# A change to a kernel

A Trainium2 kernel in raw Bass. Each change is traced through the code before it is run; then its result is given, and at the end why.

## The inputs

From the reference program:

~~~python
kernel_name = 'mk_decoder_postln_d2_seqx_r4_07c817'
~~~

The reference program's inputs, by name, type and shape:

~~~text
x: float32 [16, 256, 256]
ctx_1024: float32 [16, 256, 256]
L0_attn_wq: float32 [256, 64]
L0_attn_bq: float32 [64]
L0_attn_wqc: float32 [64, 128]
L0_attn_bqc: float32 [128]
L0_attn_wqr: float32 [256, 128]
L0_attn_bqr: float32 [128]
L0_attn_wkv: float32 [256, 64]
L0_attn_bkv: float32 [64]
L0_attn_wkr: float32 [256, 128]
L0_attn_bkr: float32 [128]
L0_attn_wkc: float32 [64, 128]
L0_attn_bkc: float32 [128]
L0_attn_wv: float32 [64, 256]
L0_attn_bv: float32 [256]
L0_attn_wo: float32 [256, 256]
L0_attn_bo: float32 [256]
L0_xattn_wq: float32 [256, 256]
L0_xattn_wk: float32 [256, 256]
L0_xattn_wv: float32 [256, 256]
L0_xattn_wo: float32 [256, 256]
L0_ffn_w_gate: float32 [1024, 256]
L0_ffn_w_up: float32 [1024, 256]
L0_ffn_w_down: float32 [256, 1024]
L1_attn_norm_scale: float32 [256]
L1_attn_in_w: float32 [512, 256]
L1_attn_in_b: float32 [512]
L1_attn_dw_w: float32 [256, 1, 3]
L1_attn_dw_b: float32 [256]
L1_attn_pw_w: float32 [256, 256]
L1_attn_pw_b: float32 [256]
L1_attn_f_win: float32 [64, 256]
L1_attn_f_wout: float32 [256, 64]
L1_attn_f_logA: float32 [64]
L1_attn_f_B: float32 [64]
L1_attn_f_C: float32 [64]
L1_attn_f_logdt: float32 []
L1_attn_b_win: float32 [64, 256]
L1_attn_b_wout: float32 [256, 64]
L1_attn_b_logA: float32 [64]
L1_attn_b_B: float32 [64]
L1_attn_b_C: float32 [64]
L1_attn_b_logdt: float32 []
L1_attn_out_w: float32 [256, 256]
L1_attn_out_b: float32 [256]
L1_xattn_W_q: float32 [256, 256]
L1_xattn_b_q: float32 [256]
L1_xattn_W_k: float32 [256, 256]
L1_xattn_b_k: float32 [256]
L1_xattn_W_v: float32 [256, 256]
L1_xattn_b_v: float32 [256]
L1_ffn_w1_w: float32 [1024, 256]
L1_ffn_w1_s: float32 [1024]
L1_ffn_w2_w: float32 [1024, 256]
L1_ffn_w2_s: float32 [1024]
L1_ffn_h1_w: float32 [1024, 1024]
L1_ffn_h1_s: float32 [1024]
L1_ffn_h2_w: float32 [1024, 1024]
L1_ffn_h2_s: float32 [1024]
L1_ffn_w3_w: float32 [256, 1024]
L1_ffn_w3_s: float32 [256]
~~~

## The kernel

This version passes the check below. Parts that the changes do not touch are left out, as marked.

~~~python
from contextlib import ExitStack
import numpy as np
import concourse.bass as bass
from concourse import mybir
P = 128
B, S, D = 16, 256, 256
TT = S // P
DT = D // P
H, HD = 16, 16
PAIRS = H // 2
SLOT = P // 2
QUAD = SLOT // HD
# ... lines 13 to 20 left out
BANK = 512
LN_EPS = 1e-5
MASKED = -1e30
# ... lines 24 to 29 left out
AX = mybir.AxisListType
# ... lines 31 to 39 left out
        last = nc.tensor.matmul(out, l, r, start=start and n == 0, stop=stop and n == len(passes) - 1, **kw)
# ... lines 41 to 68 left out
def split_weights(nc, core, name, jobs, lo_used=None):
    with ExitStack() as mem:
        def sb(name_of, shape, dt=F32):
            return mem.enter_context(nc.sbuf_tensor(f"{name}_{name_of}", shape, dt))
# ... lines 73 to 79 left out
        with nc.Block() as block:
# ... lines 81 to 85 left out
            def _(act):
                def sum_lo(u):
                    n, c = units[u]
                    act.wait_ge(lo_done, u + 1)
                    nc.scalar.activation(raw[n][:, c], f32(jobs[n][2][:, c]), ACT.Abs, accum_out=found[:, u:u + 1]).then_inc(summed, 1)
# ... lines 91 to 134 left out
        last = nc.vector.bn_aggr(core.moments[:, t, :], core.stats[:, t, :])
# ... lines 136 to 142 left out
        last = nc.vector.tensor_scalar(outs[t], core.rows[:, t, :], core.moments[:, t, 0:1],
                                       core.rstd[:, t:t + 1], ALU.subtract, ALU.mult)
    return last
def normalize_steps(nc, core, act, rstd_ready, j, outs):
    act.wait_ge(rstd_ready, j + 1)
    for t in range(len(outs)):
        nc.scalar.activation(outs[t], core.rows[:, t, :], ACT.Identity, scale=core.rstd[:, t:t + 1], bias=core.offset[:, t:t + 1])
def rstd_steps(nc, core, pool, mean_ready, rstd_ready, j, tiles, with_offset=False):
    pool.wait_ge(mean_ready, j + 1)
    nc.gpsimd.tensor_tensor(core.shifted[:, 0:tiles], core.moments[:, 0:tiles, 1], core.eps[:, 0:tiles], ALU.add)
# ... lines 153 to 155 left out
    last = nc.gpsimd.tensor_tensor(core.rstd[:, 0:tiles], core.shifted[:, 0:tiles], core.minus_half[:, 0:tiles], ALU.pow)
    if with_offset:
        pool.drain()
        last = nc.gpsimd.tensor_tensor(core.offset[:, 0:tiles], core.minus_mean[:, 0:tiles], core.rstd[:, 0:tiles], ALU.mult)
    last.then_inc(rstd_ready, 1)
def tile_of(core, i, t):
    return core.X[:, i, t * D:(t + 1) * D]
def piped_attention(nc, core, w, ctx_dram, first):
    tag = "latent" if first else "cross"
    ps, ident, ident16, masks = core.ps, core.ident, core.ident16, core.masks
    scale = HD ** -0.5
    QUADS = H // 4
    HALF = PAIRS // 2
    ROWS = 3 * HD
    with ExitStack() as mem:
        def sb(name, shape, dt=F32):
            return mem.enter_context(nc.sbuf_tensor(f"{tag}_{name}", shape, dt))
        def sem(name):
            return core.semaphore(f"{tag}_{name}")
# ... lines 175 to 178 left out
        if first:
# ... lines 180 to 188 left out
        with ExitStack() as staging:
            def raw(name, shape):
                return staging.enter_context(nc.sbuf_tensor(f"{tag}_raw_{name}", shape, F32))
            if first:
# ... lines 193 to 204 left out
            with nc.Block() as block:
                @block.sync
                def _(sp):
# ... lines 208 to 210 left out
                    if first:
# ... lines 212 to 216 left out
                        for b in range(2, B):
                            sp.dma_start(core.X[:, b, :].rearrange("p (t d) -> p t d", d=D), core.x_dram[b].rearrange("(t p) d -> p t d", p=P)).then_inc(core.x_in[b // 2], 16)
# ... lines 219 to 229 left out
                def _(dve):
                    if first:
# ... lines 232 to 237 left out
                if first:
# ... lines 239 to 245 left out
        if first:
# ... lines 247 to 252 left out
        probs = sb("probs", [P, 2, 3, BANK])
# ... lines 254 to 256 left out
        mixed, inv_sum = sb("mixed", [P, TT, H, HD]), sb("inv_sum", [P, TT, H])
        mixed_raw = core.x_plus
        ctx_in = [sem(f"ctx_in{n}") for n in range(2)]
        written = [sem(f"written{n}") for n in range(2)]
        stacked_in = [sem(f"stacked_in{n}") for n in range(2)]
        max_in = [sem(f"max_in{n}") for n in range(2)]
# ... lines 263 to 269 stand in the diff
        rope_raw, rope_biased, exchanged, roped_ready, roped_act = sem("rope_raw"), sem("rope_biased"), sem("exchanged"), sem("roped_ready"), sem("roped_act")
        content_raw, content_act, x_biased = sem("content_raw"), sem("content_act"), sem("x_biased")
        projected, rows_added, mean_ready, rstd_ready = sem("projected"), sem("rows_added"), sem("mean_ready"), sem("rstd_ready")
        ALL = slice(None)
        FIRST_RING, SECOND_RING, OUT_BANK, M0, M1 = 0, 2, 4, 6, 7
        DEEP = 5 if first else 3
        SLOTS = range(-5 if first else -3, B + 2)
        SWAP = [n ^ 4 for n in range(32)]
        def live(i):
            return 0 <= i < B
        ring = {}
        for s in SLOTS:
            for g in range(QUADS):
                for step in ("A", "turn", "B", "C"):
                    if step == "turn":
                        i, half = (s, 1) if g == 0 else (s + 1, 0)
                        if g in (0, 2) and live(i):
                            ring["turn", i, half] = len(ring)
                    elif live(s):
                        ring[step, s, g] = len(ring)
        def halved(b):
            return ps[:, b, :].rearrange("p (a s) -> p a s", s=S)
        def quarters(b):
            return ps[:, b, :].rearrange("p (a s) -> p a s", s=P)
        with nc.Block() as block:
            @block.sync
            def _(sp):
# ... lines 297 to 300 left out
                def write_parts(i):
                    sp.wait_ge(qk_ready, i + 1 if first else 2 * i + 2)
                    for n in range(2):
                        sp.dma_start(split_in[i % 3, :, :, n].rearrange("k a p s -> p (k a) s"), f32(qk[n][:].rearrange("p k a s -> p (k a) s"))).then_inc(written[i % 2], 16)
                def read_parts(i):
# ... lines 306 to 308 left out
                    for a in range(2):
                        base = ROWS * a
                        both = [split_in[i % 3, k, a].rearrange("n (d q) s -> (n d) q s", d=HD) for k in range(2)]
                        for dst, src in ((queries[i % 3][base:base + 2 * HD], both[0]), (queries[i % 3][base + 2 * HD:base + ROWS], both[0][0:HD]),
                                         (keys[i % 3][base:base + HD, :, a, :], both[1][0:HD]), (keys[i % 3][base + HD:base + ROWS, :, a, :], both[1])):
                            sp.dma_start(f32(dst), src).then_inc(stacked_in[i % 2], 16)
                if first:
# ... lines 316 to 324 left out
                for s in SLOTS:
# ... lines 326 to 329 left out
                    if 2 <= s + 4 < B:
                        load_context(s + 4)
            @block.tensor
            def _(pe):
                def query_scores(i, g, step):
                    n = 12 * i + 3 * g + "ABC".index(step)
                    if n >= 2:
                        pe.wait_ge(max_taken, n - 1)
                    if g == 0 and step == "A":
                        pe.wait_ge(stacked_in[i % 2], 128 * (i // 2) + 128)
                    b = FIRST_RING + n % 2
                    q, k = queries[i % 3], keys[i % 3]
                    if step == "C":
                        nc.tensor.matmul(quarters(b), ident16[:], masks[:, 0], start=True, stop=False, skip_group_check=True)
                        for a in range(2):
                            p = 2 * g + a
# ... lines 346 to 353 stand in the diff
                    if n >= 2:
                        pe.wait_ge(ring_used, n - 1)
                    if step == "A" and g in (0, 2):
                        pe.wait_ge(max_in[g // 2], 16 * i + 16)
# ... lines 358 to 372 stand in the diff
                    if n >= 2:
                        pe.wait_ge(ring_used, n - 1)
                    pe.wait_ge(max_split, 2 * i + half + 1)
                    for t in range(TT):
                        last = nc.tensor.transpose(ps[0:2 * 8, SECOND_RING + n % 2, t * P:(t + 1) * P], f32(max_parts[:, half, t].rearrange("p n h -> p (n h)")), ident[:])
# ... lines 378 to 384 stand in the diff
                        pe.wait_ge(evacuated, q - 1)
                    for kt in range(TT):
                        for m in range(4):
                            out = ps[2 * HD * m:2 * HD * (m + 1), OUT_BANK + q % 2, 0:S]
                            v = values[i % 3][:, kt, 4 * g + m, :]
                            if kt == 0:
                                nc.tensor.matmul(out, v, probs[:, q % 2, m // 2, S * (m % 2):S * (m % 2 + 1)], start=True, stop=False, skip_group_check=True)
                            else:
                                last = nc.tensor.matmul(out[:, P:S], v, probs[:, q % 2, 2, P * m:P * (m + 1)], start=False, stop=True, skip_group_check=True)
                    last.then_inc(weighed, 1)
                def turn_state(i):
                    if first:
# ... lines 397 to 405 left out
                    for c in range(DT):
                        for t in range(TT):
                            last = nc.tensor.transpose(halved(M1)[:, c, t * P:(t + 1) * P], core.X[:, i, t * D + c * P:t * D + (c + 1) * P], ident[:])
                    last.then_inc(xT_raw, 1)
                def project_queries(i):
                    pe.wait_ge(xT_ready, i + 1)
                    for m in range(2):
                        for c in range(DT):
                            last = product(nc, halved(M1)[:, m, :], halves(w_q, ALL, c, slice(m * P, (m + 1) * P)), halves(xT, ALL, c), c == 0, c == DT - 1)
                    last.then_inc(q_raw, 1)
                def project_keys(i):
                    pe.wait_ge(cT_ready, i + 1)
                    pe.wait_ge(qk_ready, 2 * i + 1)
                    for m in range(2):
                        for c in range(DT):
                            last = product(nc, halved(M1)[:, m, :], halves(w_k, ALL, c, slice(m * P, (m + 1) * P)), halves(cT, ALL, c), c == 0, c == DT - 1)
# ... lines 422 to 430 left out
                def project_rope(i):
                    pe.wait_ge(xT_ready, i + 1)
                    for n in range(2):
                        for c in range(DT):
                            last = product(nc, halved(M1)[:, n, :], halves(w_rope, ALL, c, n), halves(xT, ALL, c), c == 0, c == DT - 1)
                    last.then_inc(rope_raw, 1)
                def project_content(i):
                    pe.wait_ge(latent_ready, i + 1)
                    pe.wait_ge(rope_biased, min(i + 2, B))
                    if i == B - 1:
                        pe.wait_ge(values_ready, i - 1)
                    for n in range(2):
                        last = product(nc, halved(M1)[:, n, :], halves(w_con, ALL, n), halves(latent[i % 3], ALL), True, True)
                    last.then_inc(content_raw, 1)
                def latent_values(i):
                    pe.wait_ge(content_act, min(i + 2, B))
                    if i == B - 1:
                        pe.wait_ge(values_ready, i)
                    for t in range(TT):
                        last = product(nc, halved(M1)[:, t, :], halves(latent[i % 3], ALL, slice(t * P, (t + 1) * P)), halves(w_val, ALL), True, True)
                    last.then_inc(values_raw, 1)
                def project_values(i):
                    pe.wait_ge(qk_ready, 2 * i + 2)
                    for t in range(TT):
                        for c in range(DT):
                            last = product(nc, halved(M1)[:, t, :], halves(cT, ALL, c, slice(t * P, (t + 1) * P)), halves(w_v, ALL, c), c == 0, c == DT - 1)
                    last.then_inc(values_raw, 1)
                def turn_out(i, t):
                    if t == 0:
                        pe.wait_ge(evacuated, QUADS * i + QUADS)
# ... lines 461 to 464 left out
                    for g in range(QUADS):
                        last = nc.tensor.transpose(quarters(M0)[:, g, :], mixed_raw[:, g, t * P:(t + 1) * P], ident[:])
                    last.then_inc(out_turned, 1)
                def turn_mixed(i):
                    pe.wait_ge(normed, TT * i + TT)
                    for c in range(DT):
                        for t in range(TT):
                            last = nc.tensor.transpose(halved(M0)[:, c, t * P:(t + 1) * P], mixed[:, t].rearrange("p h d -> p (h d)")[:, c * P:(c + 1) * P], ident[:])
                    last.then_inc(mixedT_raw, 1)
                def project_mixed(i):
                    pe.wait_ge(mixedT_ready, i + 1)
                    if first:
                        pe.wait_ge(latent_act, min(i + 7, B))
                    for t in range(TT):
                        for c in range(DT):
                            last = product(nc, halved(M0)[:, t, :], halves(mixedT, ALL, c, slice(t * P, (t + 1) * P)), halves(w_out, ALL, c), c == 0, c == DT - 1)
                    last.then_inc(projected, 1)
                def scores(s, g, step):
                    if live(s + 1):
                        query_scores(s + 1, g, step)
                    if live(s):
                        key_scores(s, g, step)
                for s in SLOTS:
                    scores(s, 0, "A")
# ... lines 489 to 494 left out
                    scores(s, 0, "B")
                    if live(s + 2):
                        (latent_values if first else project_values)(s + 2)
                    scores(s, 0, "C")
                    scores(s, 1, "A")
                    if live(s + DEEP):
                        turn_state(s + DEEP)
                    scores(s, 1, "B")
# ... lines 503 to 532 left out
            def _(act):
                def exponentials(i, g, step):
                    q = QUADS * i + g
                    act.wait_ge(shifted, 12 * i + 3 * g + "ABC".index(step) + 1)
                    if step == "A" and q >= 2:
                        act.wait_ge(weighed, q - 1)
                    nc.scalar.activation(probs[:, q % 2, "ABC".index(step), :], ps[:, SECOND_RING + ring[step, i, g] % 2, :], ACT.Exp, scale=scale).then_inc(ring_used, 1)
                def copy_maxima(i, half):
                    act.wait_ge(turned, 2 * i + half + 1)
                    if i >= 1:
                        act.wait_ge(max_in[half], 16 * i)
                    nc.scalar.copy(maxT[:, half, :], ps[0:2 * 8, SECOND_RING + ring["turn", i, half] % 2, 0:S]).then_inc(ring_used, 1)
                def spread_maxima(i, half):
                    act.wait_ge(ring_used, ring["turn", i, half] + 1)
                    first = 2 * ROWS + 2 * 8 * half
# ... lines 548 to 555 left out
                def state_hi(i):
                    act.wait_ge(xT_raw, i + 1)
                    nc.scalar.copy(xT[0][:], halved(M1)).then_inc(xT_hi, 1)
                def projected_hi(i, n, raw, done):
# ... lines 560 to 562 left out
                    nc.scalar.copy(qk[0][:, n], halved(M1)).then_inc(done, 1)
# ... lines 564 to 575 left out
                def content_gelu(i):
# ... lines 577 to 579 left out
                    for n in range(2):
                        last = nc.scalar.activation(qk_f[:, n, 0, :], halved(M1)[:, n, :], ACT.Gelu, bias=b_con[:, n:n + 1])
# ... lines 582 to 585 left out
                def mixed_hi(i):
                    act.wait_ge(mixedT_raw, i + 1)
                    nc.scalar.copy(mixedT[0][:], halved(M0)).then_inc(mixedT_hi, 1)
                def normalize(i):
                    act.wait_ge(rstd_ready, i + 1)
                    for t in range(TT):
                        n = TT * (i % 2) + t
                        nc.scalar.activation(tile_of(core, i, t), core.rows[:, n, :], ACT.Identity, scale=core.rstd[:, n:n + 1], bias=core.offset[:, n:n + 1])
                if first:
                    act.wait_ge(biases_in, BIASES)
                for s in SLOTS:
                    if live(s):
                        exponentials(s, 0, "A")
                        copy_maxima(s, 1)
                        exponentials(s, 0, "B")
# ... lines 601 to 603 left out
                    if live(s):
                        exponentials(s, 0, "C")
# ... lines 606 to 610 left out
                    if live(s):
                        exponentials(s, 1, "B")
                        exponentials(s, 1, "C")
# ... lines 614 to 616 left out
                    if live(s):
                        exponentials(s, 2, "B")
# ... lines 619 to 622 left out
                    if live(s + DEEP):
                        if first:
# ... lines 625 to 627 left out
                    if live(s):
                        exponentials(s, 2, "C")
# ... lines 630 to 633 left out
                    if live(s):
                        exponentials(s, 3, "B")
                    if not first and live(s + 3):
                        projected_hi(s + 3, 1, k_raw, k_hi)
                    if live(s):
                        exponentials(s, 3, "C")
                    if live(s - 2):
                        normalize(s - 2)
                    if first:
# ... lines 643 to 648 left out
            def _(pool):
# ... lines 650 to 657 left out
                def row_statistics(i):
                    tiles = slice(TT * (i % 2), TT * (i % 2 + 1))
                    pool.wait_ge(mean_ready, i + 1)
                    nc.gpsimd.tensor_tensor(core.shifted[:, tiles], core.moments[:, tiles, 1], core.eps[:, tiles], ALU.add)
# ... lines 662 to 666 left out
                def split_latent(i):
                    pool.wait_ge(latent_act, i + 1)
                    if i >= 3:
                        pool.wait_ge(values_raw, i - 2)
                    nc.gpsimd.tensor_copy(latent[i % 3][0][:], latent_f[:])
                    pool.drain()
                    nc.gpsimd.tensor_tensor(latent[i % 3][1][:], latent_f[:], f32(latent[i % 3][0][:]), ALU.subtract).then_inc(latent_ready, 1)
                def heads_hi(i):
                    pool.wait_ge(content_act, i + 1)
                    pool.wait_ge(roped_act, i + 1)
                    if i >= 1:
                        pool.wait_ge(written[(i - 1) % 2], 32 * ((i - 1) // 2) + 32)
                    nc.gpsimd.tensor_copy(qk[0][:], qk_f[:]).then_inc(q_hi, 1)
                def rotate(i):
                    pool.wait_ge(rope_biased, i + 1)
                    pool.wait_ge(exchanged, i + 1)
                    if i >= 1:
                        pool.wait_ge(roped_act, i)
                    nc.gpsimd.tensor_tensor(roped, biased, rope[:, 0:1, :].to_broadcast([P, 2, S]), ALU.mult)
                    nc.gpsimd.tensor_tensor(turned_by[:], turned_by[:], rope[:, 1:2, :].to_broadcast([P, 2, S]), ALU.mult)
                    pool.drain()
                    nc.gpsimd.tensor_tensor(roped, roped, turned_by[:], ALU.add).then_inc(roped_ready, 1)
                def add_bias(i):
# ... lines 690 to 711 stand in the diff
                    n = 12 * i + 3 * g + "ABC".index(step)
                    dve.wait_ge(scored, n + 1)
                    half, first = g // 2, 4 * (g % 2)
                    if step == "C":
                        out, scores = neg_max[:, half, 0, first:first + 4], quarters(FIRST_RING + n % 2)
# ... lines 717 to 723 stand in the diff
                        dve.wait_ge(turned, 2 * i + half - 1)
                    nc.vector.tensor_copy(max_parts[:, half, :, 0], neg_max[:, half])
                    dve.drain()
                    nc.vector.tensor_sub(max_parts[:, half, :, 1], neg_max[:, half], f32(max_parts[:, half, :, 0])).then_inc(max_split, 1)
                def state_lo(i):
                    dve.wait_ge(xT_hi, i + 1)
                    nc.vector.tensor_sub(xT[1][:], halved(M1), f32(xT[0][:])).then_inc(xT_ready, 1)
                def projected_lo(i, n, done):
                    dve.wait_ge(done, i + 1)
                    nc.vector.tensor_sub(qk[1][:, n], halved(M1), f32(qk[0][:, n])).then_inc(qk_ready, 1)
                def copy_values(i):
                    dve.wait_ge(values_raw, i + 1)
                    out, source = values[i % 3][:, :, :, 0:HD], halved(M1).rearrange("p t (h d) -> p t h d", d=HD)
                    if first:
# ... lines 738 to 755 left out
                def mixed_lo(i):
                    dve.wait_ge(mixedT_hi, i + 1)
                    nc.vector.tensor_sub(mixedT[1][:], halved(M0), f32(mixedT[0][:])).then_inc(mixedT_ready, 1)
                def add_rows(i):
                    tiles = slice(TT * (i % 2), TT * (i % 2 + 1))
                    dve.wait_ge(projected, i + 1)
                    if first:
                        dve.wait_ge(x_biased, i + 1)
                    nc.vector.tensor_add(core.rows[:, tiles], halved(M0), core.X[:, i, :].rearrange("p (t d) -> p t d", d=D)).then_inc(rows_added, 1)
# ... lines 765 to 771 left out
                if first:
                    dve.wait_ge(biases_in, BIASES)
                for s in SLOTS:
# ... lines 775 to 778 left out
                    if live(s + 1):
                        maxima(s + 1, 0, "B")
                    if live(s + 2):
                        copy_values(s + 2)
                    if live(s + 1):
                        maxima(s + 1, 0, "C")
                    if first and live(s + 3):
# ... lines 786 to 790 left out
                    if live(s + 1):
                        maxima(s + 1, 1, "B")
                    if live(s - 1):
                        normalize_out(s - 1, 0)
                    if live(s + 1):
                        maxima(s + 1, 1, "C")
# ... lines 797 to 800 left out
                    if live(s + 1):
                        maxima(s + 1, 2, "B")
                    if not first and live(s + 3):
                        projected_lo(s + 3, 0, q_hi)
                    if live(s + 1):
                        maxima(s + 1, 2, "C")
# ... lines 807 to 809 left out
                    if live(s + 1):
                        maxima(s + 1, 3, "B")
                    if first and live(s + 5):
                        exchange(s + 5)
                    if not first and live(s + 3):
                        projected_lo(s + 3, 1, k_hi)
                    if live(s + 1):
                        maxima(s + 1, 3, "C")
                        split_maxima(s + 1, 1)
def quantized_feed_forward(nc, core, w_gate, w_up, w_down):
    ps = core.ps
    weights = (w_gate, w_up, w_down)
    TILES = B * TT
    with ExitStack() as mem:
        def sb(name, shape, dt=F32):
            return mem.enter_context(nc.sbuf_tensor(f"quant_{name}", shape, dt))
        def sem(name):
            return core.semaphore(f"quant_{name}")
# ... lines 828 to 846 left out
        def wide(b):
# ... lines 848 to 850 left out
        with nc.Block() as block:
# ... lines 852 to 907 left out
            def _(act):
# ... lines 909 to 911 left out
                def gate_tile(n, e, t, i):
# ... lines 913 to 915 left out
                    nc.scalar.activation(gate[:, t, :], wide(GATE_BANK), ACT.Silu, scale=in_scale[:, e, 0, t:t + 1]).then_inc(gated, 1)
                def integers_of_hidden(n, t):
                    act.wait_ge(h_turned, n + 1)
                    nc.scalar.activation(h_qT[:, t].rearrange("p c s -> p (c s)"), wide(HT_BANK), ACT.Copy, bias=-ROUND).then_inc(hT_ready, 1)
# ... lines 920 to 925 left out
                for u in range(6):
                    act.wait_ge(raw_in[u], 16)
                    nc.scalar.activation(flat[u // 2][:, (u % 2) * INNER:(u % 2 + 1) * INNER], raw[:, u, :], ACT.Abs, accum_out=sums[:, u:u + 1]).then_inc(summed, 1)
# ... lines 929 to 945 left out
            def _(pool):
# ... lines 947 to 966 left out
                def round_hidden(n, t):
                    pool.wait_ge(h_measured, n + 1)
                    nc.gpsimd.tensor_scalar(hidden[:, t, :], hidden[:, t, :], h_inv[:, t:t + 1], ROUND, ALU.mult, ALU.add).then_inc(h_rounded, 1)
# ... lines 970 to 989 left out
            def _(dve):
# ... lines 991 to 996 left out
                def hidden_product(n, e, t):
                    dve.wait_ge(gated, n + 1)
                    dve.wait_ge(up_raw, n + 1)
                    nc.vector.scalar_tensor_tensor(hidden[:, t, :], wide(UP_BANK), in_scale[:, e, 1, t:t + 1], gate[:, t, :], ALU.mult, ALU.mult).then_inc(hidden_ready, 1)
# ... lines 1001 to 1009 left out
                def add_row(n, i, e, t):
                    dve.wait_ge(down_raw, n + 1)
                    nc.vector.scalar_tensor_tensor(core.rows[:, TT * e + t, :], ps[:, Y_BANK, 0:D], out_scale[:, t:t + 1],
                                                   tile_of(core, i, t), ALU.mult, ALU.add).then_inc(row_added, 1)
# ... lines 1014 to 1031 left out
                nc.vector.tensor_reduce(w_sum[:], ps[:, Y_BANK, 0:6].rearrange("p (n a) -> p n a", a=2), AX.X, ALU.add).then_inc(row_added, 1)
# ... lines 1033 to 1053 left out
def state_space(nc, core, w):
    ps = core.ps
    RMS_EPS, SMALL_A = 1e-6, 1e-6
    with ExitStack() as mem:
        def sb(name, shape, dt=F32):
            return mem.enter_context(nc.sbuf_tensor(f"ssm_{name}", shape, dt))
        def sem(name):
            return core.semaphore(f"ssm_{name}")
# ... lines 1062 to 1070 left out
        dt, neg_a, a_dt, decay, small, usual, denom, frac, drive = (sb(n, [P, 1]) for n in (
# ... lines 1072 to 1105 left out
        with nc.Block() as block:
# ... lines 1107 to 1158 left out
            def _(act):
# ... lines 1160 to 1163 left out
                nc.scalar.activation(decay[:], a_dt[:], ACT.Exp, scale=-1.0).then_inc(decay_exp, 1)
# ... lines 1165 to 1194 left out
                def pair_steps(j, last_pair):
# ... lines 1196 to 1209 left out
                    for e in chains:
                        act.wait_ge(u_raw, nth(j, e))
                        nc.scalar.activation(driven[e][:], ps[:, CB * e + UB, 0:S], ACT.Copy, scale=drive[:]).then_inc(u_driven, 1)
                    for e in chains:
                        act.wait_ge(scanned, nth(j, e))
                        nc.scalar.activation(y[e][0][:], states[e][:], ACT.Copy, scale=c_out[:]).then_inc(y_hi, 1)
# ... lines 1216 to 1339 left out
def full_attention(nc, core, w, ctx_dram):
    ps = core.ps
    scale = D ** -0.5
    with ExitStack() as mem:
        def sb(name, shape, dt=F32):
            return mem.enter_context(nc.sbuf_tensor(f"full_{name}", shape, dt))
        def sem(name):
            return core.semaphore(f"full_{name}")
# ... lines 1348 to 1359 left out
        probs, probsT = chained(sb, "probs", [P, TT, S]), chained(pair, "probsT", [P, TT, S])
# ... lines 1361 to 1365 left out
        scored, bias_ready, exped, pT_raw, pT_hi, pT_ready, out_raw, rows_added, mean_ready, rstd_ready = (sem(n) for n in (
# ... lines 1367 to 1371 left out
        with nc.Block() as block:
            @block.sync
            def _(sp):
                def load_pair(j):
                    for e in chains:
                        sp.dma_start(core.x_now[:, TT * e:TT * (e + 1), :].rearrange("p t d -> p (t d)"), core.X[:, CHAINS * j + e, :]).then_inc(x_copied, 16)
# ... lines 1378 to 1386 left out
            def _(pe):
# ... lines 1388 to 1404 left out
                def pair_steps(j, last_pair):
                    keys_and_queries(1, j)
                    for e in chains:
# ... lines 1408 to 1412 left out
                        last.then_inc(scored, 1)
# ... lines 1414 to 1482 left out
            def _(dve):
# ... lines 1484 to 1500 left out
                def pair_steps(j, last_pair):
                    for e in chains:
                        dve.wait_ge(scored, nth(j, e))
                        nc.vector.tensor_reduce(neg_max[e][:], bank(e, SB), AX.X, ALU.max, negate=True)
                        dve.drain()
                        nc.vector.tensor_scalar(bias[e][:], neg_max[e][:], scale, None, ALU.mult).then_inc(bias_ready, 1)
# ... lines 1507 to 1538 left out
def feed_forward(nc, core, w):
# ... lines 1540 to 1560 left out
    with ExitStack() as mem:
        def sb(name, shape, dt=F32):
            return mem.enter_context(nc.sbuf_tensor(f"ffn_a_{name}", shape, dt))
        def sem(name):
            return core.semaphore(f"ffn_a_{name}")
# ... lines 1566 to 1582 left out
        with nc.Block() as block:
            @block.sync
            def _(sp):
                def load_chunk(j):
                    for b in range(CT // TT):
                        sp.dma_start(x_in[:, b * TT:(b + 1) * TT, :].rearrange("p t d -> p (t d)"),
                                     core.X[:, CT // TT * j + b, :]).then_inc(x_copied, 16)
# ... lines 1590 to 1636 left out
            def _(act):
# ... lines 1638 to 1640 left out
                def gate_tile(j, m):
                    act.wait_ge(gate_raw, IT * j + m + 1)
                    nc.scalar.activation(gate[:, m % 2], ps[:, GATE_BANK + m % 2, :], ACT.Silu, scale=s1[:, m:m + 1]).then_inc(gated, 1)
                def chunk_steps(j, last_chunk):
# ... lines 1645 to 1649 left out
                    for o in range(IT):
# ... lines 1651 to 1653 left out
                        nc.scalar.activation(result[:, o % 2], ps[:, H1_BANK + o % 2, :], ACT.Gelu, scale=sh[:, o:o + 1]).then_inc(result_ready, 1)
# ... lines 1655 to 1688 left out
    with ExitStack() as mem:
        def sb(name, shape, dt=F32):
            return mem.enter_context(nc.sbuf_tensor(f"ffn_b_{name}", shape, dt))
        def sem(name):
            return core.semaphore(f"ffn_b_{name}")
# ... lines 1694 to 1709 left out
        with nc.Block() as block:
# ... lines 1711 to 1726 left out
            def _(pe):
                def program(three_passes):
                    def chunk_steps(j, last_chunk):
# ... lines 1730 to 1734 left out
                        for c in range(IT):
                            pe.wait_ge(hT_ready, IT * j + c + 1)
                            for t in range(CT):
                                last = product(nc, ps[:, Y_BANK + t // TT, (t % TT) * D:(t % TT + 1) * D],
                                               halves(hT, ALL, c, slice(t * P, (t + 1) * P)), halves(w3, ALL, c), c == 0 and t % TT == 0, c == IT - 1,
                                               None if three_passes else 1, skip_group_check=True)
# ... lines 1741 to 1745 left out
            def _(act):
# ... lines 1747 to 1750 left out
                def chunk_steps(j, last_chunk):
                    for o in range(IT):
# ... lines 1753 to 1755 left out
                        nc.scalar.activation(hidden[:, o % 2], ps[:, H2_BANK + o % 4, :], ACT.Gelu, scale=sh[:, o:o + 1]).then_inc(hidden_ready, 1)
# ... lines 1757 to 1768 left out
            def _(dve):
# ... lines 1770 to 1773 left out
                def chunk_steps(j, last_chunk):
# ... lines 1775 to 1782 left out
                    for b in range(CT // TT):
# ... lines 1784 to 1788 left out
                        nc.vector.tensor_add(core.rows[:, tiles, :], core.x_plus[:, tiles, :], core.X[:, 2 * j + b, :].rearrange("p (t d) -> p t d", d=D))
# ... lines 1790 to 1795 left out
def decoder(nc, a, out):
    with ExitStack() as sems, ExitStack() as mem:
        core = Core()
        core.nc, core.stage_semaphores = nc, []
        core.X = mem.enter_context(nc.sbuf_tensor("state", [P, B, TT * D], F32))
        core.ps = mem.enter_context(nc.psum_tensor("ps", [P, 8, BANK], F32))
        def small(name, shape, dt=F32):
# ... lines 1803 to 1808 stand in the diff
            "shifted", "rstd", "minus_half", "eps", "minus_mean", "offset", "zeros"))
        core.x_in = [sems.enter_context(nc.semaphore(f"x_in{n}")) for n in range(B // 2)]
        core.x_dram = a["x"]
        const_in = sems.enter_context(nc.semaphore("const_in"))
        with nc.Block() as block:
            @block.sync
            def _(sp):
                sp.dma_start(core.ident[:], a["c_ident"]).then_inc(const_in, 16)
                sp.dma_start(core.mask_f[:, 0, :], a["c_mask"][0]).then_inc(const_in, 16)
                sp.dma_start(core.mask_f[:, 1, :], a["c_mask"][1]).then_inc(const_in, 16)
                for b in range(2):
                    sp.dma_start(core.X[:, b, :].rearrange("p (t d) -> p t d", d=D), a["x"][b].rearrange("(t p) d -> p t d", p=P)).then_inc(core.x_in[0], 16)
            @block.vector
            def _(dve):
# ... lines 1823 to 1829 stand in the diff
        with ExitStack() as heads_mem:
            core.queries = [heads_mem.enter_context(nc.sbuf_tensor(f"queries{n}", [P, PAIRS, S], F32R)) for n in range(3)]
            core.keys = [heads_mem.enter_context(nc.sbuf_tensor(f"keys{n}", [P, PAIRS, 2, S], F32R)) for n in range(3)]
            core.values = [heads_mem.enter_context(nc.sbuf_tensor(f"values{n}", [P, TT, H, 2 * HD], F32)) for n in range(3)]
            core.ones_rows = nc.dram_tensor("ones_rows", [2 * H, PAIRS, 2, S], F32, kind="Internal").ap()
            piped_attention(nc, core, {k[8:]: v for k, v in a.items() if k.startswith("L0_attn")} | {k: v for k, v in a.items() if k.startswith("c_")}, None, True)
# ... lines 1836 to 1847 left out
        with nc.Block() as block:
            @block.sync
            def _(sp):
                for b in range(B):
                    sp.dma_start(out[b].rearrange("(t p) d -> p t d", p=P), core.X[:, b, :].rearrange("p (t d) -> p t d", d=D)).then_inc(out_done, 16)
                sp.wait_ge(out_done, 16 * B)
# ... lines 1854 to 1862 left out
def laid_out(name, value):
# ... lines 1864 to 1883 left out
    if name == "ctx_1024":
        return value.transpose(0, 2, 1).reshape(B, DT, P, S).transpose(0, 2, 1, 3)
# ... lines 1886 to 1896 left out
def kernel(**inputs):
# ... lines 1898 to 1905 left out
    out = nc.dram_tensor("out_x", (B, S, D), F32, kind="ExternalOutput").ap()
    decoder(nc, args, out)
    return run_bass_kernel_spmd(nc, [arrays], core_ids=[0]).results[0]["out_x"]
~~~

## The check

Each version is built for the chip and then run in the instruction-level simulator with its race detector on. The run must end, and the outputs must be finite and agree with the reference within bounds. A version can fail by a data race, a semaphore race, a deadlock, NaN or inf, wrong values, a read of memory that it has not written, or a refusal by the build. The simulator fills memory that was never written with NaN and refuses most reads of bytes that still belong to an earlier tile. The race detector takes semaphore waits and drains, with what follows from them, as order. Queue order serves between TensorE's matmuls and transposes, except in the row-tile case below; on another engine it does not order a compute instruction's write after an earlier compute instruction's read, whatever the distance. It also counts as data races, when nothing orders them, two engines on one PSUM bank and 32-partition quadrant, reads included; two matmuls from different row tiles of one tiling mode into one bank and quadrant; and two Pool instructions in which different Q7 cores both read or both write the same 16 partitions, the cores being counted from each operand's start partition. A wait on an engine's compute instruction covers its earlier compute instructions. Most reads of SBUF or PSUM bytes last written under another tensor's name are refused, padding included.

## Change 1, to the kernel above

~~~diff
--- before.py
+++ after.py
@@ -263,7 +263,7 @@
         xT_raw, xT_hi, xT_ready, cT_ready = sem("xT_raw"), sem("xT_hi"), sem("xT_ready"), sem("cT_ready")
         q_raw, q_hi, k_raw, k_hi, qk_ready = sem("q_raw"), sem("q_hi"), sem("k_raw"), sem("k_hi"), sem("qk_ready")
         values_raw, values_ready = sem("values_raw"), sem("values_ready")
-        scored, max_taken, max_split, turned, ring_used = sem("scored"), sem("max_taken"), sem("max_split"), sem("turned"), sem("ring_used")
+        selected, scored, max_taken, max_split, turned, ring_used = sem("selected"), sem("scored"), sem("max_taken"), sem("max_split"), sem("turned"), sem("ring_used")
         shifted, weighed, evacuated = sem("shifted"), sem("weighed"), sem("evacuated")
         out_turned, normed, mixedT_raw, mixedT_hi, mixedT_ready = sem("out_turned"), sem("normed"), sem("mixedT_raw"), sem("mixedT_hi"), sem("mixedT_ready")
         latent_raw, latent_act, latent_ready = sem("latent_raw"), sem("latent_act"), sem("latent_ready")
@@ -346,8 +346,7 @@
                             last = nc.tensor.matmul(quarters(b)[:, 2 * a:2 * a + 2, :], q[0:2 * ROWS, p, 0:P], k[0:2 * ROWS, p, :, 0:P], start=False, stop=True, skip_group_check=True)
                     else:
                         p = 2 * g + "AB".index(step)
-                        nc.tensor.matmul(halved(b)[:, :, P:S], ident16[:], masks[:, 0, 0:2], start=True, stop=False, skip_group_check=True)
-                        last = nc.tensor.matmul(halved(b), q[0:2 * ROWS, p, P:S], k[0:2 * ROWS, p], start=False, stop=True, skip_group_check=True)
+                        last = nc.tensor.matmul(halved(b), q[0:2 * ROWS, p, P:S], k[0:2 * ROWS, p], start=True, stop=True, skip_group_check=True)
                     last.then_inc(scored, 1)
                 def key_scores(i, g, step):
                     n = ring[step, i, g]
@@ -358,15 +357,13 @@
                     b = SECOND_RING + n % 2
                     q, k = queries[i % 3], keys[i % 3]
                     if step == "C":
-                        nc.tensor.matmul(quarters(b), ident16[:], masks[:, 1], start=True, stop=False, skip_group_check=True)
                         for m in range(4):
                             p, a = 2 * g + m // 2, m % 2
-                            last = nc.tensor.matmul(quarters(b)[:, m, :], k[:, p, a, P:S], q[:, p, P:S], start=False, stop=True, skip_group_check=True)
+                            last = nc.tensor.matmul(quarters(b)[:, m, :], k[:, p, a, P:S], q[:, p, P:S], start=True, stop=True, skip_group_check=True)
                     else:
                         p = 2 * g + "AB".index(step)
-                        nc.tensor.matmul(halved(b)[:, :, 0:P], ident16[:], masks[:, 1, 0:2], start=True, stop=False, skip_group_check=True)
                         for a in range(2):
-                            last = nc.tensor.matmul(halved(b)[:, a, :], k[:, p, a, 0:P], q[:, p, :], start=False, stop=True, skip_group_check=True)
+                            last = nc.tensor.matmul(halved(b)[:, a, :], k[:, p, a, 0:P], q[:, p, :], start=True, stop=True, skip_group_check=True)
                     last.then_inc(shifted, 1)
                 def turn_maxima(i, half):
                     n = ring["turn", i, half]
@@ -378,7 +375,7 @@
                     last.then_inc(turned, 1)
                 def weigh(i, g):
                     q = QUADS * i + g
-                    pe.wait_ge(ring_used, ring["C", i, g] + 1)
+                    pe.wait_ge(selected, 2 * q + 2)
                     if g == 0:
                         pe.wait_ge(values_ready, i + 1)
                     if q >= 2:
@@ -690,22 +687,37 @@
                     pool.wait_ge(xT_raw, i + 1)
                     rows = core.X[:, i, :].rearrange("p (t d) -> p t d", d=D)
                     nc.gpsimd.tensor_tensor(rows, rows, b_out[:].to_broadcast([P, TT, D]), ALU.add).then_inc(x_biased, 1)
+                def select_causal(i, g):
+                    tile = probs[:, (QUADS * i + g) % 2]
+                    wide = tile[:, 0:2].rearrange("p b (a s) -> p b a s", s=S)[:, :, :, 0:P]
+                    square = tile[:, 2].rearrange("p (m s) -> p m s", s=P)
+                    pool.wait_ge(ring_used, ring["B", i, g] + 1)
+                    nc.gpsimd.affine_select(wide, wide, pattern=[[0, 2], [0, 2], [1, P]], compare_op=ALU.is_ge, fill=0.0, base=0, channel_multiplier=-1).then_inc(selected, 1)
+                    pool.wait_ge(ring_used, ring["C", i, g] + 1)
+                    nc.gpsimd.affine_select(square, square, pattern=[[0, 4], [1, P]], compare_op=ALU.is_ge, fill=0.0, base=0, channel_multiplier=-1).then_inc(selected, 1)
                 if first:
                     pool.wait_ge(biases_in, BIASES)
                 for s in SLOTS:
-                    if first:
-                        if live(s + 4):
-                            split_latent(s + 4)
-                        if live(s + 3):
-                            heads_hi(s + 3)
-                        if live(s + 4):
-                            rotate(s + 4)
+                    if first and live(s + 4):
+                        split_latent(s + 4)
+                    if first and live(s + 3):
+                        heads_hi(s + 3)
+                    if live(s):
+                        select_causal(s, 0)
                     if live(s - 2):
                         row_statistics(s - 2)
+                    if first and live(s + 4):
+                        rotate(s + 4)
+                    if live(s):
+                        select_causal(s, 1)
                     if first and live(s + 5):
                         add_bias(s + 5)
+                    if live(s):
+                        select_causal(s, 2)
                     if not first and live(s + 3):
                         split_context(s + 3)
+                    if live(s):
+                        select_causal(s, 3)
             @block.vector
             def _(dve):
                 def maxima(i, g, step):
@@ -717,7 +729,12 @@
                     else:
                         first += 2 * "AB".index(step)
                         out, scores = neg_max[:, half, 1, first:first + 2], halved(FIRST_RING + n % 2)
-                    nc.vector.tensor_reduce(out, scores, AX.X, ALU.max, negate=True).then_inc(max_taken, 1)
+                    if step == "C":
+                        nc.vector.tensor_reduce(out, scores, AX.X, ALU.max, negate=True).then_inc(max_taken, 1)
+                        return
+                    for m in range(2):
+                        last = nc.vector.tensor_tensor_reduce(scores[:, m], scores[:, m], core.causal[:], scale=-1.0, scalar=-2 * MASKED, op0=ALU.add, op1=ALU.min, accum_out=out[:, m:m + 1])
+                    last.then_inc(max_taken, 1)
                 def split_maxima(i, half):
                     dve.drain()
                     if i >= 1:
@@ -1803,6 +1820,7 @@
             return mem.enter_context(nc.sbuf_tensor(name, shape, dt))
         core.ident, core.ident16 = small("ident", [P, P]), small("ident16", [P, P], BF16)
         core.mask_f, core.masks = small("mask_f", [P, 2, P]), small("masks", [P, 2, 4, P], BF16)
+        core.causal = small("causal", [P, S])
         core.x_now, core.x_plus, core.rows = (small(n, [P, CHAINS * TT, D]) for n in ("x_now", "x_plus", "rows"))
         core.stats, core.moments = small("stats", [P, CHAINS * TT, 6]), small("moments", [P, CHAINS * TT, 2])
         core.shifted, core.rstd, core.minus_half, core.eps, core.minus_mean, core.offset, core.zeros = (small(n, [P, CHAINS * TT]) for n in (
@@ -1823,7 +1841,9 @@
                 nc.vector.memset(core.eps[:], LN_EPS)
                 nc.vector.memset(core.zeros[:], 0.0)
                 nc.vector.memset(core.minus_half[:], -0.5)
+                nc.vector.memset(core.causal[:, 0:P], 0.0)
                 dve.wait_ge(const_in, 48)
+                nc.vector.tensor_copy(core.causal[:, P:S], core.mask_f[:, 0, :])
                 nc.vector.tensor_copy(core.ident16[:], core.ident[:])
                 for n in range(2):
                     nc.vector.tensor_copy(core.masks[:, n], core.mask_f[:, n:n + 1, :].to_broadcast([P, 4, P]))
~~~

### Trace

1. The hunks, in order.
 - The semaphore tuple gains `selected`, one per call of `piped_attention`.
 - `query_scores` steps A and B drop the mask matmul on banks 0 and 1 and start with `start=True`.
 - `key_scores` drops the mask matmul in all steps on banks 2 and 3; each product has `start=True`.
 - `weigh` waits on `selected >= 2 * q + 2` in place of `ring_used`.
 - Pool gains `select_causal` on `probs`, four calls per slot; `rotate(s + 4)` moves behind `select_causal(s, 0)` and `row_statistics`.
 - `maxima` steps A and B become two `tensor_tensor_reduce`, writing back into PSUM, with `accum_out` in `neg_max`.
 - `core.causal` [P, 256] F32 is added, 1 KiB per partition.
 - The setup block fills it by a memset and a copy.

2. Accumulation flags. In step C, four matmuls write four disjoint 128-column pieces of one bank, each with `start=True`. The Trainium skill's PSUM page says a first matmul clears written bits over the bank and quadrants, not data. No later matmul accumulates into these pieces, so clearing a neighbour's bits changes nothing. The same holds for two 256-column halves in A and B. `query_scores` A and B is one 512-column product, exactly one bank. Its K is 96 partitions, as before. Closed.

3. Is the query mask the same? It was added to `halved(b)[:, :, P:S]` from `masks[:, 0, 0:2]`, a copy of `mask_f[:, 0]`. `core.causal` is 0 in 0:128 and `mask_f[:, 0, :]` in 128:256, and is added to each `scores[:, m]` of 256 columns. Shapes agree. With the sum scaled by -1.0 and reduced by min from 2e30, the result is the negated maximum, which `negate=True` used to give. A masked entry gives about 1e30, below the start value, and never wins over a real score. `out[:, m:m+1]` is [P, 1]. One tensor input is PSUM and the other SBUF, both from partition 0; the output is fp32 in PSUM, allowed for VectorE. Closed by the operand shapes.

4. Who writes `core.causal` first? `memset(core.causal[:, 0:P], 0.0)` covers the left half; the copy after `dve.wait_ge(const_in, 48)` covers the right. All three counted DMAs have landed at 48 at least if no other increments come earlier; the two x loads use `x_in`. The block ends before `piped_attention`. All 256 columns are written under that name.

5. Does the in-place PSUM write collide with PE? Step n=2 on bank 0 waits for `max_taken >= 1`, which comes from step 0's last reduce; that increment covers the earlier reduce on the same engine. Step n=191 waits for 190, covering step 189 on its bank. DVE waits `scored >= n + 1` before touching the bank. The two reduces use disjoint columns and disjoint `neg_max` columns; `split_maxima` begins with `dve.drain()`. So the write lies inside the window the read already had.

6. Does `select_causal` keep the right triangle? The key products put keys on partitions and queries on the free axis. A and B hold, per head, 256 queries against keys 0:128; `wide` is [P, 2, 2, 128], queries 0:128. The kept condition is `s - p >= 0`, query at or after key. C holds four 128 by 128 pieces, keys and queries both in 128:256, again `s - p >= 0`. Queries 128:256 against keys 0:128 stay unmasked, as before. The contents of `c_mask` are not printed, but skipping keys 128:256 for queries 0:128 in `weigh` fits only a causal mask. Both operands are SBUF fp32 `probs`, so Pool may touch them. Each pattern has three or two free dims, matching the views.

7. Can the unmasked exponential overflow? The maximum is over allowed keys, so a forbidden key can exceed it. With scale 0.25, overflow needs a raw excess above about 350. Inputs are not printed; ordinary projected states with 16-wide heads do not reach it. `affine_select` then fills zero rather than multiplying, so finite large values vanish.

8. Ordering on `probs`. For q=0: ACT writes A, B, C; Pool waits `ring_used >= ring["B"]+1`, selects `wide`; waits C, selects `square`; `selected` reaches 2; `weigh` needs 2. For q=2, ACT step A waits `weighed >= 1`, after `weigh(0)`, hence after both selects. For q=63, `weigh` needs 128, the full count of 64 calls times 2. Pool issues g=0..3 in each live slot, the same order. ACT increments `ring_used` in ring order: A, `copy_maxima(s, 1)`, B, C. Both selects start at partition 0, so each Q7 core keeps its own partitions. No race is found.

9. Is there a wait cycle in the first stage? `exponentials(s, 2, "A")` needs `weighed >= 4s + 1`, so `weigh(s, 0)`, so `select_causal(s, 0)`, behind `split_latent(s + 4)` and `heads_hi(s + 3)`. `heads_hi(s + 3)` needs `content_act >= s + 4`; PE itself needs that in `latent_values(s + 2)`, just after `scores(s, 0, "B")`, so it is early. `split_latent(s + 4)` needs `latent_act >= s + 5`; `turn_state(s + 4)` belongs to slot s-1, so this too is early work. `roped_act >= s + 4` follows `rotate(s + 3)` in Pool's slot s-1. The exact ACT line for the rope is left out.

10. Does moving `rotate(s + 4)` matter? It now waits for ACT's C of group 0 and for `mean_ready >= s - 1`. Its result feeds `heads_hi(s + 4)` in the next slot. ACT consuming `roped_ready` of s+4 before `exponentials(s, 0, "C")` would close a cycle; lines 601 to 603 are left out, so this stays open but unsupported. `normalize(s - 2)` is at ACT's slot end, after every exponential of s, so `row_statistics` in the middle is in time.

11. The second stage: `split_context(s + 3)` now follows `select_causal(s, 2)`, which needs ACT's 2C. ACT's `projected_hi(s + 3, 1, k_raw, k_hi)` stands between 3B and 3C, after 2C. PE's `project_keys(s + 3)` would have to stand after `scores(s, 2, "C")`; lines 503 to 532 are left out. DVE evacuates the queries between maxima 2B and 2C, and `project_keys` waits for that evacuation, which points to a place after 2C. It fits, without proof.

12. `selected` adds one semaphore and `causal` 1 KiB; neither total can be formed. The removed `ring_used` wait in `weigh` is implied through Pool's wait on C.

13. Nothing printed fails. The riskiest new access is Pool's in-place write of `probs` between ACT and PE, closed by `pe.wait_ge(selected, 2 * q + 2)` and ACT's `weighed` wait. The residual risk is a deadlock through the unprinted places of `project_keys` and the rope step. The forecast is a pass.

Verdict before the run: it passes the check (chance of passing: 72 in 100).

### Result

The version produced NaN or inf.

~~~text
NonfiniteError: dt.float32@ps_set+1536:[[4096, 128], [1, 512]]_acted has 9 nonfinite elements, 0.01373291015625%
~~~

## Why change 1 failed

Another version passed the same check. Against the failing version (the hunks that bear on the fault; 2 others are left out):

~~~diff
--- before.py
+++ after.py
@@ -357,13 +357,15 @@
                     b = SECOND_RING + n % 2
                     q, k = queries[i % 3], keys[i % 3]
                     if step == "C":
+                        nc.tensor.matmul(quarters(b), ident16[:], masks[:, 1], start=True, stop=False, skip_group_check=True)
                         for m in range(4):
                             p, a = 2 * g + m // 2, m % 2
-                            last = nc.tensor.matmul(quarters(b)[:, m, :], k[:, p, a, P:S], q[:, p, P:S], start=True, stop=True, skip_group_check=True)
+                            last = nc.tensor.matmul(quarters(b)[:, m, :], k[:, p, a, P:S], q[:, p, P:S], start=False, stop=True, skip_group_check=True)
                     else:
                         p = 2 * g + "AB".index(step)
+                        nc.tensor.matmul(halved(b)[:, :, 0:P], ident16[:], masks[:, 1, 0:2], start=True, stop=False, skip_group_check=True)
                         for a in range(2):
-                            last = nc.tensor.matmul(halved(b)[:, a, :], k[:, p, a, 0:P], q[:, p, :], start=True, stop=True, skip_group_check=True)
+                            last = nc.tensor.matmul(halved(b)[:, a, :], k[:, p, a, 0:P], q[:, p, :], start=False, stop=True, skip_group_check=True)
                     last.then_inc(shifted, 1)
                 def turn_maxima(i, half):
                     n = ring["turn", i, half]
@@ -687,37 +689,22 @@
                     pool.wait_ge(xT_raw, i + 1)
                     rows = core.X[:, i, :].rearrange("p (t d) -> p t d", d=D)
                     nc.gpsimd.tensor_tensor(rows, rows, b_out[:].to_broadcast([P, TT, D]), ALU.add).then_inc(x_biased, 1)
-                def select_causal(i, g):
-                    tile = probs[:, (QUADS * i + g) % 2]
-                    wide = tile[:, 0:2].rearrange("p b (a s) -> p b a s", s=S)[:, :, :, 0:P]
-                    square = tile[:, 2].rearrange("p (m s) -> p m s", s=P)
-                    pool.wait_ge(ring_used, ring["B", i, g] + 1)
-                    nc.gpsimd.affine_select(wide, wide, pattern=[[0, 2], [0, 2], [1, P]], compare_op=ALU.is_ge, fill=0.0, base=0, channel_multiplier=-1).then_inc(selected, 1)
-                    pool.wait_ge(ring_used, ring["C", i, g] + 1)
-                    nc.gpsimd.affine_select(square, square, pattern=[[0, 4], [1, P]], compare_op=ALU.is_ge, fill=0.0, base=0, channel_multiplier=-1).then_inc(selected, 1)
                 if first:
                     pool.wait_ge(biases_in, BIASES)
                 for s in SLOTS:
-                    if first and live(s + 4):
-                        split_latent(s + 4)
-                    if first and live(s + 3):
-                        heads_hi(s + 3)
-                    if live(s):
-                        select_causal(s, 0)
+                    if first:
+                        if live(s + 4):
+                            split_latent(s + 4)
+                        if live(s + 3):
+                            heads_hi(s + 3)
+                        if live(s + 4):
+                            rotate(s + 4)
                     if live(s - 2):
                         row_statistics(s - 2)
-                    if first and live(s + 4):
-                        rotate(s + 4)
-                    if live(s):
-                        select_causal(s, 1)
                     if first and live(s + 5):
                         add_bias(s + 5)
-                    if live(s):
-                        select_causal(s, 2)
                     if not first and live(s + 3):
                         split_context(s + 3)
-                    if live(s):
-                        select_causal(s, 3)
             @block.vector
             def _(dve):
                 def maxima(i, g, step):
~~~

The named tensor is `ps` at offset 1536 = 3 × 512, so bank 3, which is `SECOND_RING` + 1, read whole by ACT's `exponentials`. Nine of 128 × 512 elements are 0.0137 %, as printed.

The change takes the mask matmul out of `key_scores`, so forbidden key/query pairs reach `ACT.Exp` unmasked. The subtracted maximum still covers allowed keys only: `core.causal` and, for step C, the mask that `query_scores` keeps. An allowed score is therefore at most about 0 after the shift. A forbidden one has no bound, and with `scale = HD ** -0.5` = 0.25 an excess over about 355 overflows fp32. The message does not name the step; `ring` puts the first Exp, step A of group 0 of image 0, at position 1 and so in bank 3.

`affine_select` runs only after the Exp, and the check refuses a nonfinite value on the way. The check's text lists NaN or inf as a failure; that one met on the way counts is shown by the message.

The repair restores `nc.tensor.matmul(halved(b)[:, :, 0:P], ident16[:], masks[:, 1, 0:2], start=True, ...)` and the step C twin, so forbidden entries enter Exp hugely negative. That removes the overflow itself. On a chip the infinities would likely lie only where `fill=0.0` replaces them; that select was not run, so harm is unclear.

The trace in hindsight. Step 7 went wrong. It saw the mechanism, that "a forbidden key can exceed it", and found the right threshold, about 350. It then closed on "ordinary projected states with 16-wide heads do not reach it", an assumption about inputs and weights that no printed line bounds. It also leaned on "`affine_select` then fills zero", although the run stops at a NaN or inf met on the way, before the select of those elements, as the message shows.

The printed order would have shown it: the maximum is taken with the mask, the Exp without it, and the select waits on `ring_used`, which the Exp itself increments. The removed mask matmul was the only thing holding forbidden entries below the shift.

Step 13's "Nothing printed fails" and its forecast of a pass rested on step 7 and were wrong. It ranked a deadlock as the residual risk. No run settles that: this one stopped at the infinity, and the passing version restores the old Pool order and drops `selected`. Steps 2 to 6 and 8 recount correctly; the changed `maxima` and `core.causal` stay in the passing version.

To carry over. When a mask moves from before an exponential to after it, check that the subtracted maximum covers every element the exponential still evaluates. A later fill does not help a check that refuses intermediate infinities.
